# A change to a kernel

A Trainium2 kernel in raw Bass. Each change is traced through the code before it is run; then its result is given, and at the end why.

## The inputs

The reference program's inputs, by name, type and shape:

~~~text
L0_attn_emb: float32 [4, 1024, 128]
L0_attn_Wa_w: float32 [8, 128, 128]
L0_attn_Wa_b: float32 [8, 128]
L0_attn_Wb_w: float32 [8, 128, 128]
L0_attn_Wb_b: float32 [8, 128]
L0_attn_C_w: float32 [8, 128, 128]
L0_attn_C_b: float32 [8, 128]
L0_attn_D_w: float32 [128, 128]
L0_attn_D_b: float32 [128]
L0_attn_Wout_w: float32 [128, 128]
L0_attn_Wout_b: float32 [128]
L0_attn_hn_g: float32 [8, 128]
L0_attn_hn_b: float32 [8, 128]
L0_attn_head_w: float32 [8]
L0_attn_ffn1_w: float32 [512, 128]
L0_attn_ffn1_b: float32 [512]
L0_attn_ffn2_w: float32 [128, 512]
L0_attn_ffn2_b: float32 [128]
L0_attn_proj_w: float32 [128, 128]
L0_attn_proj_b: float32 [128]
L0_attn_norm_g: float32 [128]
L0_attn_norm_b: float32 [128]
L0_ffn_Wfc_s: float32 [128, 512]
L0_ffn_bfc_s: float32 [512]
L0_ffn_Wproj_s: float32 [512, 128]
L0_ffn_bproj_s: float32 [128]
L0_ffn_Wr: float32 [128, 8]
L0_ffn_Wfc: float32 [8, 128, 512]
L0_ffn_bfc: float32 [8, 512]
L0_ffn_Wproj: float32 [8, 512, 128]
L0_ffn_bproj: float32 [8, 128]
L1_attn_Wq: float32 [128, 128]
L1_attn_bq: float32 [128]
L1_attn_Wk: float32 [128, 128]
L1_attn_bk: float32 [128]
L1_attn_Wv: float32 [128, 128]
L1_attn_bv: float32 [128]
L1_attn_Wo: float32 [128, 128]
L1_attn_bo: float32 [128]
L1_ffn_W1: float32 [512, 128]
L1_ffn_b1: float32 [512]
L1_ffn_W2: float32 [128, 512]
L1_ffn_b2: float32 [128]
~~~

## The kernel

This version passes the check below. Parts that the changes do not touch are left out, as marked.

~~~python
from contextlib import ExitStack
import concourse.bass as bass
from concourse import mybir
F32 = mybir.dt.float32
F32R = mybir.dt.float32r
F16 = mybir.dt.float16
U32 = mybir.dt.uint32
I32 = mybir.dt.int32
ACT = mybir.ActivationFunctionType
ALU = mybir.AluOpType
AX_X = mybir.AxisListType.X
P = 128
EPS = 1e-5
class Steps:
    def __init__(self, eng, sem, apart):
        self.apart = apart
        self.eng, self.sem, self.total, self.turn, self.n = eng, sem, 0, 0, 0
    def done(self, ins):
        ins.then_inc(self.sem, 1)
        self.n += 1
    def wait(self):
        self.eng.wait_ge(self.sem, self.total + self.turn + self.n)
    def link(self, ins):
        self.done(ins)
        self.wait()
    def link_apart(self, ins):
        self.link(ins)
        self.eng.sem_inc(self.apart, 1)
# ... lines 29 to 38 left out
    def at(self, name, n, m=None):
        if m is None:
            return self.sems[name], self.run * self.totals[name] + n
        return self.sems[name][m], self.run * self.totals[name][m] + n
def macaron_kernel(nc, t):
    E = P
    TOKENS, _ = t["x"].shape
    BATCHES = 4
    TB = 4
    TW = TB * P
    TILES = TOKENS // TW
    BLOCKS = TOKENS // P
    MLPS = t["w_mlp"].shape[0]
    EXPERTS = MLPS - 1
# ... lines 53 to 57 left out
    TOP = 2
    assert TW * TILES == TOKENS and SEQ == 2 * TW
    ROWS = TOKENS
    LISTED = TOP * TOKENS // TW + EXPERTS - 1
    with ExitStack() as ctx:
        def sb(name, shape, dt=F32):
            return ctx.enter_context(nc.sbuf_tensor(name, shape, dt))
        def sem(name):
            return ctx.enter_context(nc.semaphore(name))
        bank = [ctx.enter_context(nc.psum_tensor(f"bank{n}", [P, TW], F32)) for n in range(8)]
        xs = nc.dram_tensor("xs", [TOKENS, E], F32, kind="Internal").ap()
        ys = nc.dram_tensor("ys", [LISTED * TW, E], F32, kind="Internal").ap()
        wq = nc.dram_tensor("wq", [EXPERTS, 2, P, 2 * HC * P], F32, kind="Internal").ap()
        X = sb("X", [P, BLOCKS, E])
# ... lines 72 to 74 left out
        got = sb("got", [P, 2, TOP, TB, E])
# ... lines 76 to 88 left out
        at = [0]
# ... lines 90 to 95 left out
        rows = sb("rows_sb", [P, t["rows"].shape[0]])
        woutb_row, projb_row, ng_row, nb_row = (rows[:, P * n:P * n + P] for n in range(4))
        head_w = rows[:, 8 * P:8 * P + NH]
        ident = sb("ident", [P, P])
# ... lines 100 to 105 left out
        block_no = sb("block_no", [P, LISTED, EXPERTS])
# ... lines 107 to 111 left out
        before = sb("before", [P, P])
# ... lines 113 to 120 left out
        xT_all = sb("xT", [P, TILES, TW])
        xT = xT_all[:, 0]
        hid = sb("hid", [P, HC, TW])
        hid_hi = sb("hid_hi", [P, 2 * HC, TW], F32R)
        hid_lo = sb("hid_lo", [P, 2 * HC, TW], F32R)
        xh = sb("xh", [P, 2, TW], F32R)
        xl = sb("xl", [P, 2, TW], F32R)
        x_hi, x_lo = xh[:, 0], xl[:, 0]
        acc = sb("acc", [P, TW])
        part = sb("part", [P, TW])
        gate_b = sb("gate_b", [P, 2, TW])
        c_dma = sem("weights_loaded")
        x_dma = [sem(f"x_loaded_{n}") for n in range(3)]
        const_ready = sem("const_ready")
        phase_done = sem("phase_done")
        stored = sem("stored")
        dve_steps_sem, pool_steps_sem, act_steps_sem = sem("dve_step"), sem("pool_step"), sem("act_step")
# ... lines 138 to 143 stand in the diff
        def turn(pe, out, src):
            for b in range(TB):
                ins = nc.tensor.transpose(out[:, b * P:(b + 1) * P], src(b), ident[:])
            return ins
# ... lines 148 to 150 left out
        XIN, YOUT = 4, 4
        xin = spare_all[:, 0:XIN].rearrange("p a (b e) -> p a b e", b=TB)
        y_out = spare_all[:, XIN:XIN + YOUT]
# ... lines 154 to 157 left out
        top, top_at = (sb(k, [P, TOP, BLOCKS]) for k in ("top", "top_at"))
# ... lines 159 to 161 left out
        at_place = gate_b[:, 1].rearrange("p (k n e) -> p k n e", k=TOP, e=EXPERTS)
        lead = sb("lead", [P, BLOCKS])
        half_tanh = sb("half_tanh", [P, BLOCKS])
        gain_of = sb("gain_of", [P, TOP, BLOCKS])
        pick = sb("pick", [P, TOP, BLOCKS, EXPERTS])
        picks_r = sb("picks_r", [P, BLOCKS * EXPERTS], F32R)
        newly, upto, base = (a.rearrange("p n e -> p (n e)").rearrange("p (e n) -> p e n", e=EXPERTS) for a in for_while[5:])
        place = sb("place", [P, BLOCKS, EXPERTS])
        spot_f, spot_n, spot_hi, spot_lo = (sb(k, [P, TOP * BLOCKS]) for k in ("spot_f", "spot_n", "spot_hi", "spot_lo"))
        COLUMNS = LISTED * TB
        UNITS = TOP * TILES
        marks_lo = sb("marks_lo", [P, 2, TB, P], F16)
        marks_hi = sb("marks_hi", [P, 2, TB, COLUMNS], F16)
        column_no16 = sb("column_no16", [P, P], F16)
        row_f, row_over, row_free = (sb(k, [P, COLUMNS]) for k in ("row_f", "row_over", "row_free"))
        list_row = sb("list_row", [P, COLUMNS], U32)
        y_slots = sb("y_slots", [P, TOP, BLOCKS], U32)
# ... lines 179 to 184 stand in the diff
        is_of = sb("is_of", [P, LISTED, EXPERTS])
        tab_f = sb("tab_f", [P, LISTED])
        tab = sb("tab", [P, LISTED], I32)
        wide = sb("wide", [P, LISTED, HC, EXPERTS])
        b_up_of = sb("b_up_of", [P, LISTED, HC])
        b_dn_of = sb("b_dn_of", [P, LISTED])
        shared_in = sem("shared_in")
        raw_in = [sem(f"raw_in_{n}") for n in range(2)]
        wq_stored = [sem(f"wq_stored_{n}") for n in range(WRING)]
        w_hi_ready, w_lo_ready = sem("w_hi_ready"), sem("w_lo_ready")
        NBLK = TILES + LISTED
        STEPS = NBLK * HC
        SHARED = TILES * HC
        LAG, SHARED_LAG = HC, HC - 1
        RING = 2 * HC
        TAIL = 2 * HC
        assert HC == 4
        moe_totals = dict(
# ... lines 203 to 213 stand in the diff
        FIRST_MARKS = 2 * HC
        ROWS_AT = FIRST_MARKS + 2 * (UNITS - 1) // 3 + 2
        def units_at(n):
            return [u for u in range(UNITS) if FIRST_MARKS + 2 * u // 3 == n]
# ... lines 218 to 229 left out
        def down_at(n):
            m = n - SHARED_LAG
            return m if 0 <= m < SHARED else n - LAG if SHARED + LAG <= n < STEPS + LAG else None
        def hi_by_dve(n):
            return n >= SHARED and n % HC == 1
        def moe_pe(pe, s, first):
# ... lines 236 to 257 left out
            def take(j):
                pe.wait_ge(*s.at("xin_in", 16 * TB * (j // XIN + 1), j % XIN))
                if j > 0:
                    pe.wait_ge(*s.at("x_lo_ready", j))
                turn(pe, bank[7], lambda b: xin[:, j % XIN, b]).then_inc(s["taken"], 1)
            def up(n):
# ... lines 264 to 267 left out
                if j >= 0 and c == 0:
                    pe.wait_ge(*s.at("x_lo_ready", j + 1))
                    pe.wait_ge(*s.at("up_in", 16 * (j // WRING + 1), j % WRING))
                if ups_before(n) > 0:
                    pe.wait_ge(*s.at("gelu_done", ups_before(n)))
                if j < 0:
                    nc.tensor.matmul(out[:], w_shared[:, 0, c * P:(c + 1) * P], xT_all[:, k], start=True, stop=True).then_inc(s["up_done"], 1)
# ... lines 275 to 277 left out
                nc.tensor.matmul(out[:], w_up(j, 0, c), xl[:, j % 2], start=False, stop=True).then_inc(s["up_done"], 1)
            def down(n):
# ... lines 280 to 283 left out
                if j < 0:
                    pe.wait_ge(*s.at("gelu_done", n + 1))
# ... lines 286 to 290 left out
                pe.wait_ge(*s.at("lo_done", n - SHARED + 1))
# ... lines 292 to 326 left out
        def moe_act(act, s, first):
# ... lines 328 to 340 left out
            def take(j):
                act.wait_ge(*s.at("taken", j + 1))
                if j >= 2:
                    act.wait_ge(*s.at("up_done", (TILES + j - 1) * HC))
                nc.scalar.copy(xh[:, j % 2], bank[7][:]).then_inc(s["x_hi_ready"], 1)
            def gelu(n):
                k, c = n // HC, n % HC
                if k == TILES and c == 0:
                    act.wait_ge(*s.at("table_ready", 2))
                act.wait_ge(*s.at("up_done", n + 1))
                if HC <= n < SHARED + HC:
                    act.wait_ge(*s.at("down_done", n - HC + 1))
                if n >= SHARED + HC:
                    act.wait_ge(*s.at("lo_done", n - SHARED - HC + 1))
                if n >= SHARED + RING:
                    act.wait_ge(*s.at("down_done", n - RING + 1))
                bias = b_up[:, c:c + 1] if k < TILES else b_up_of[:, k - TILES, c:c + 1]
                if n >= SHARED and not hi_by_dve(n):
                    nc.scalar.activation(hid_hi[:, n % RING], bank[up_bank(n)][:], ACT.Gelu_apprx_tanh, bias=bias)
                nc.scalar.activation(hid[:, n % HC], bank[up_bank(n)][:], ACT.Gelu_apprx_tanh, bias=bias).then_inc(s["gelu_done"], 1)
            def step(n):
# ... lines 362 to 364 left out
                if n < STEPS:
# ... lines 366 to 375 left out
            for n in range(STEPS + TAIL):
                step(n)
                if first and weights_at(n) is not None:
                    split_weights(weights_at(n))
# ... lines 380 to 385 stand in the diff
                   allow_small_or_imprecise_dtypes=True).then_inc(const_ready, 1)
            g.iota(free_row[:], [[0, 1]], base=-TOKENS // 2, channel_multiplier=TOKENS // P,
                   allow_small_or_imprecise_dtypes=True).then_inc(const_ready, 1)
            steps.link(g.memset(not_first[:], 1.0))
            g.memset(not_first[:, :, 0:1], 0.0).then_inc(const_ready, 1)
        def moe_pool(pool, steps, s, first):
# ... lines 392 to 397 left out
            def fetch_rows(j):
                if j == 0:
                    pool.wait_ge(*s.at("rows_ready", 1))
                    pool.wait_ge(*s.at("xn_stored", 16 * TILES))
                if j >= XIN:
                    pool.wait_ge(*s.at("taken", j - XIN + 1))
                pool.wait_ge(*s.at("up_done", HC * (TILES + j - 3) + 2))
# ... lines 405 to 410 left out
                find_rstd(i)
            if first:
                late_consts(g, steps)
# ... lines 414 to 430 stand in the diff
            nc.gpsimd.indirect_dma_start(out=rows_of(i, ring)[:, k, b], out_offset=None, in_=ys,
                                         in_offset=bass.IndirectOffsetOnAxis(ap=y_slots[:, k, n:n + 1], axis=0))\
                .then_inc(s["fetched"][i % ring], 16)
        def moe_combine(dve, steps, s, i, ring):
            v = nc.vector
            dve.wait_ge(*s.at("fetched", 16 * TOP * TB * (i // ring + 1), i % ring))
            for k in range(TOP):
                for b in range(TB):
                    n = i * TB + b
                    ins = v.scalar_tensor_tensor(X[:, n], rows_of(i, ring)[:, k, b], gain_of[:, k, n:n + 1], X[:, n], ALU.mult, ALU.add)
                steps.link(ins)
            dve.sem_inc(s["combined"], 1)
        def moe_dve(dve, steps, s, first):
            v = nc.vector
            def find_stats(i):
                if i > 0:
                    dve.wait_ge(*s.at("stats_ready", i))
                for b in range(TB):
                    ins = v.bn_stats(stats[:, b], X[:, i * TB + b])
# ... lines 450 to 453 left out
            def normalize(i):
                dve.wait_ge(*s.at("rstd_ready", i + 1))
                for n in range(i * TB, (i + 1) * TB):
                    ins = v.tensor_scalar(xn_all[:, n], X[:, n], mv_all[:, n, 0:1], rstd_all[:, n:n + 1], ALU.subtract, ALU.mult)
                ins.then_inc(s["xn_ready"], 1)
            def route():
                by_token = bank[2][:, 0:BLOCKS * EXPERTS].rearrange("p (n e) -> p n e", e=EXPERTS)
                of_rank = lambda a: a.unsqueeze(2).broadcast_to([P, BLOCKS, EXPERTS])
                fall = falling[:].unsqueeze(1).broadcast_to([P, BLOCKS, EXPERTS])
                dve.wait_ge(*s.at("logits_in", TILES))
                for k in range(TOP):
                    of = by_token if k == 0 else rest
                    steps.link(v.tensor_reduce(top[:, k], of, AX_X, ALU.max))
                    steps.link(v.tensor_tensor(equal, of, of_rank(top[:, k]), ALU.is_equal))
                    steps.link(v.tensor_tensor(ranked, equal, fall, ALU.mult))
                    steps.link(v.tensor_reduce(top_at[:, k], ranked, AX_X, ALU.max))
# ... lines 470 to 474 left out
                v.tensor_tensor(lead[:], top[:, 0], top[:, 1], ALU.subtract).then_inc(s["lead_ready"], 1)
            def find_spots():
# ... lines 477 to 482 left out
                steps.done(v.tensor_tensor(base, upto, newly, ALU.subtract))
                steps.link(v.tensor_tensor(over[:], upto[:, :, BLOCKS - 1:BLOCKS].broadcast_to([P, EXPERTS, TILES]), block_starts[:], ALU.is_gt))
                steps.link(v.tensor_reduce(blocks_of[:], over[:], AX_X, ALU.add))
                steps.link(v.tensor_tensor_scan(ends[:], every[:, 0:EXPERTS], blocks_of[:], 0.0, ALU.mult, ALU.add))
                steps.link(v.tensor_tensor(begins[:], ends[:], blocks_of[:], ALU.subtract))
                steps.link(v.scalar_tensor_tensor(upto, along(begins[:]), float(TW), base, ALU.mult, ALU.add))
                steps.link(v.tensor_tensor(place[:], bank[6][:, W:].rearrange("p (n e) -> p n e", e=EXPERTS),
                                           upto.rearrange("p e n -> p n e"), ALU.add))
                steps.link(v.tensor_tensor(at_place, pick[:], place[:].unsqueeze(1).broadcast_to([P, TOP, BLOCKS, EXPERTS]), ALU.mult))
                steps.link(v.tensor_reduce(spot_f[:].rearrange("p (k n) -> p k n", k=TOP), at_place, AX_X, ALU.add))
# ... lines 493 to 495 left out
                steps.link(v.scalar_tensor_tensor(spot_lo[:], spot_hi[:], -float(P), spot_f[:], ALU.mult, ALU.add))
                v.tensor_copy(y_slots[:].rearrange("p k n -> p (k n)"), spot_f[:]).then_inc(s["spots_ready"], 1)
# ... lines 498 to 506 left out
            def keep_rows():
                dve.wait_ge(*s.at("marks_in", UNITS))
                marks = bank[6][:, TW - COLUMNS:]
                steps.done(v.tensor_scalar(row_over[:], marks, 0.0, None, ALU.is_gt))
                steps.link(v.tensor_scalar(row_free[:], marks, 0.0, free_row[:, 0:1], ALU.is_equal, ALU.mult))
                steps.link(v.scalar_tensor_tensor(row_f[:], marks, float(TOKENS // 2), row_over[:], ALU.add, ALU.subtract))
                steps.link(v.tensor_tensor(row_f[:], row_f[:], row_free[:], ALU.add))
                v.tensor_copy(list_row[:], row_f[:]).then_inc(s["rows_ready"], 1)
            def find_experts():
                by_block = [P, LISTED, EXPERTS]
                steps.link(v.tensor_tensor(past[:], block_no[:], ends[:].unsqueeze(1).broadcast_to(by_block), ALU.is_ge))
                steps.link(v.tensor_reduce(expert_of[:], past[:], AX_X, ALU.add))
                steps.done(v.tensor_tensor(is_of[:], expert_no[:].unsqueeze(1).broadcast_to(by_block),
# ... lines 520 to 525 stand in the diff
                for c in range(HC):
                    ins = v.tensor_tensor(wide[:, :, c], is_of[:], up_of[:, c].unsqueeze(1).broadcast_to(by_block), ALU.mult)
                steps.link(ins)
                steps.link(v.tensor_reduce(b_up_of[:], wide[:], AX_X, ALU.add))
                steps.link(v.tensor_tensor(past[:], is_of[:], b_dn[:, 1:].unsqueeze(1).broadcast_to(by_block), ALU.mult))
                v.tensor_reduce(b_dn_of[:], past[:], AX_X, ALU.add).then_inc(s["table_ready"], 1)
# ... lines 532 to 535 left out
            def split_weights(m):
                dve.wait_ge(w_hi_ready, m + 1)
                dst = wr[:, m % WRING]
                v.tensor_tensor(dst[:, :, 1], halves(stage[:, m % 2]), dst[:, :, 0].bitcast(F32), ALU.subtract).then_inc(w_lo_ready, 1)
            def rest_of_x(j):
                dve.wait_ge(*s.at("x_hi_ready", j + 1))
                if j >= 2:
                    dve.wait_ge(*s.at("up_done", (TILES + j - 1) * HC))
                v.tensor_tensor(xl[:, j % 2], bank[7][:], xh[:, j % 2].bitcast(F32), ALU.subtract).then_inc(s["x_lo_ready"], 1)
            def split_hidden(n):
                dve.wait_ge(*s.at("gelu_done", n + 1))
# ... lines 547 to 549 left out
                v.tensor_tensor(hid_lo[:, q], hid[:, n % HC], hid_hi[:, q].bitcast(F32), ALU.subtract).then_inc(s["lo_done"], 1)
            def evict(k):
# ... lines 552 to 554 left out
                if k == TILES:
                    dve.wait_ge(*s.at("table_ready", 2))
                v.tensor_scalar(y_f[k % 2], bank[3 + k % 2][:], b_dn_of[:, k - TILES:k - TILES + 1], None, ALU.add)\
                    .then_inc(s["evicted"], 1)
            def finish(k):
                dve.wait_ge(*s.at("back_in", k + 1))
                if k < TILES:
                    tile = X[:, k * TB:(k + 1) * TB].rearrange("p b e -> p (b e)")
                    v.scalar_tensor_tensor(tile, bank[5][:], 0.5, tile, ALU.mult, ALU.add).then_inc(s["finished"], 1)
                else:
                    j = k - TILES
                    if j >= YOUT:
                        dve.wait_ge(*s.at("y_stored", 16 * (j // YOUT), j % YOUT))
                    v.tensor_copy(y_out[:, j % YOUT], bank[5][:]).then_inc(s["finished"], 1)
            def step(n):
# ... lines 570 to 574 left out
                if SHARED <= n < STEPS:
# ... lines 576 to 601 left out
            if first:
                dve.wait_ge(const_ready, CONSTS)
            find_spots()
            for n in range(HC, STEPS + TAIL):
# ... lines 606 to 609 left out
                    split_weights(weights_at(n))
                for u in units_at(n):
                    mark(u)
                if n == ROWS_AT - 3:
# ... lines 614 to 619 stand in the diff
            sp.wait_ge(*s.at("xn_ready", i + 1))
            sp.dma_start(xs[i * TW:(i + 1) * TW].rearrange("(b p) e -> p b e", p=P), xn_all[:, i * TB:(i + 1) * TB])\
                .then_inc(s["xn_stored"], 16)
        def moe_sp(sp, s, first):
            if not first:
                for i in range(TILES):
                    store_xn(sp, s, i)
            sp.wait_ge(*s.at("table_ready", 1))
            if first:
                for m in range(WRING):
                    sp.wait_ge(wq_stored[m], 32 * len(range(m, EXPERTS, WRING)))
            def load_up(j):
                if j >= WRING:
                    sp.wait_ge(*s.at("up_done", (TILES + j - WRING + 1) * HC))
                e = sp.value_load(tab[0:1, j:j + 1], min_val=0, max_val=EXPERTS - 1)
                sp.dma_start(wr[:, j % WRING, 0].rearrange("p l n -> p (l n)").bitcast(F32),
                             wq[bass.ds(e, 1), 0].rearrange("a p n -> p (a n)")).then_inc(s["up_in"][j % WRING], 16)
            def load_dn(j):
                if j >= WRING:
                    sp.wait_ge(*s.at("down_done", (TILES + j - WRING + 1) * HC))
                e = sp.value_load(tab[0:1, j:j + 1], min_val=0, max_val=EXPERTS - 1)
                sp.dma_start(wr[:, j % WRING, 1].rearrange("p l n -> p (l n)").bitcast(F32),
                             wq[bass.ds(e, 1), 1].rearrange("a p n -> p (a n)")).then_inc(s["dn_in"][j % WRING], 16)
            def store_y(j):
                sp.wait_ge(*s.at("finished", TILES + j + 1))
                sp.dma_start(ys[j * TW:(j + 1) * TW].rearrange("(b p) e -> p b e", p=P),
                             y_out[:, j % YOUT].rearrange("p (b e) -> p b e", b=TB)).then_inc(s["y_stored"][j % YOUT], 16)
# ... lines 647 to 649 left out
            for j in range(LISTED + 3):
                if j + 2 < LISTED:
                    load_up(j + 2)
                if 2 <= j + 1 < LISTED:
# ... lines 654 to 663 left out
        def setup_pe_at(pe, piece):
            if piece == 1:
                pe.wait_ge(setup_dve, 1)
                nc.tensor.matmul(bank[6][:, 0:P], head_bias[:].broadcast_to([P, P]), wout, start=True, stop=True).then_inc(setup_pe, 1)
# ... lines 668 to 676 left out
        def setup_dve_at(dve, steps, piece):
# ... lines 678 to 693 left out
            if piece in (2, 3):
# ... lines 695 to 697 left out
                v.tensor_tensor(half, half, bank[6][:], ALU.subtract).then_inc(setup_dve, 1)
            if piece == 4:
# ... lines 700 to 705 left out
                v.tensor_reduce(mags2[:, 1:2], scratch, AX_X, ALU.add).then_inc(setup_dve, 1)
# ... lines 707 to 745 left out
        def mix_sems():
            return {k: sem(f"mix_{k}") for k in (
# ... lines 748 to 759 left out
        def mix_pe(pe, s):
# ... lines 761 to 779 left out
            def project_head(q):
                i, h = divmod(q, NH)
                if h == 0:
                    pe.wait_ge(s["x_lo_ready"], i + 1)
# ... lines 784 to 798 left out
            def dx_of(i):
                pe.wait_ge(s["x_lo_ready"], i + 1)
# ... lines 801 to 805 left out
            def base(i):
# ... lines 807 to 817 left out
            def up(i, n):
                pe.wait_ge(s["uT_ready"], i + 1)
                for c in (2 * n, 2 * n + 1):
                    if c == 0 and i + 2 < TILES:
                        pe.wait_ge(s["x_lo_ready"], i + 3)
# ... lines 823 to 841 left out
            pe.wait_ge(s["rows_ready"], 1)
# ... lines 843 to 869 left out
        def mix_act(act, s):
# ... lines 871 to 904 left out
            def keep_x(i):
                act.wait_ge(s["xn_turned"], i + 1)
                nc.scalar.copy(xh[:, i % 2], bank[7][:]).then_inc(s["x_hi_ready"], 1)
# ... lines 908 to 954 left out
        def mix_pool(pool, steps, s, moe):
# ... lines 956 to 979 left out
            def add_head(q):
# ... lines 981 to 983 left out
                if q > 0:
                    pool.wait_ge(s["added"], q)
                pool.wait_ge(s["share_ready"], q + 1)
# ... lines 987 to 993 stand in the diff
                tile, before_it, two_before = mix_tiles(n)
                if 0 <= n - 3 < HEADS:
                    add_head(n - 3)
# ... lines 997 to 1002 left out
                for m in ((2 * n, 2 * n + 1) if n < FETCH_LEAD else (n + FETCH_LEAD,)):
                    if m < (TILES - 2) * TOP * TB:
                        moe_fetch(pool, moe, 2 + m // (TOP * TB), m % (TOP * TB), FETCHED)
        def mix_dve(dve, steps, s, moe):
            v = nc.vector
            def combine(i, k):
                if k == 0:
                    dve.wait_ge(*moe.at("fetched", 16 * TOP * TB * (i // FETCHED + 1), i % FETCHED))
                for b in range(TB):
                    n = i * TB + b
                    ins = v.scalar_tensor_tensor(X[:, n], rows_of(i, FETCHED)[:, k, b], gain_of[:, k, n:n + 1], X[:, n],
                                                 ALU.mult, ALU.add)
                steps.link(ins)
                if k == TOP - 1:
                    dve.sem_inc(moe["combined"], 1)
            def x_stats(i):
                for b in range(TB):
                    ins = v.bn_stats(stats[:, b], X[:, i * TB + b])
                if i > 0:
                    dve.wait_ge(s["rstd_ready"], i)
                steps.link(ins)
                for b in range(TB):
                    ins = v.bn_aggr(mv[:, b], stats[:, b])
                ins.then_inc(s["stats_ready"], 1)
            def rest_of_x(i):
                dve.wait_ge(s["x_hi_ready"], i + 1)
                v.tensor_tensor(xl[:, i % 2], bank[7][:], xh[:, i % 2].bitcast(F32), ALU.subtract).then_inc(s["x_lo_ready"], 1)
# ... lines 1030 to 1048 left out
            def carry_head(q):
                i, h = divmod(q, NH)
                if i % 2 == 0:
                    dve.wait_ge(s["hs_ready"], q + 1)
                    steps.done(v.tensor_copy(carry[:, h:h + 1], hs[:, q % 2, TW - 1:TW]))
# ... lines 1054 to 1075 left out
            def u_of(i):
                dve.wait_ge(s["un_ready"], i + 1)
                steps.link(v.tensor_tensor(u[:], u[:], ng_row.unsqueeze(1).broadcast_to([P, TB, P]), ALU.mult))
                v.tensor_tensor(u[:], u[:], z[i % 2], ALU.add).then_inc(s["u_ready"], 1)
            def add_to_x(i):
# ... lines 1081 to 1086 stand in the diff
            for k in range(2):
                ins = v.tensor_copy(mix_hi[:, k], rows_at[k])
            steps.link(ins)
            for k in range(2):
                ins = v.scalar_tensor_tensor(mix_rows[:, k].rearrange("r (b e) -> r b e", e=P),
                                             rows_at[k].unsqueeze(1).broadcast_to([2, TB, P]), ident[0:2, 1:2],
                                             mix_hi[:, k].bitcast(F32).unsqueeze(1).broadcast_to([2, TB, P]), ALU.mult, ALU.subtract)
            ins.then_inc(s["rows_ready"], 1)
# ... lines 1095 to 1103 stand in the diff
                tile, before_it, two_before = mix_tiles(n)
                add_at = 1 if n < NH else 0
                if phase in (add_at, add_at + 1) and n // NH + 1 < TILES:
                    combine(tile + 1, phase - add_at)
                if phase == H_AT and two_before is not None:
# ... lines 1109 to 1120 left out
                if phase == add_at + 1 and n // NH + 1 < TILES:
                    x_stats(tile + 1)
# ... lines 1123 to 1127 left out
            dve.sem_inc(phase_done, 1)
# ... lines 1129 to 1131 left out
        assert HALF == TW and TB == 4
        ADD_ROWS, STATS_1, TURN_1, UP_1, DOWN_1, BACK_1, TURN_LA, VK, QS, CHUNK_0 = range(10)
        KEEP_Y, OUT, NORM_3, TURN_3, UP_3, DOWN_3, BACK_3 = range(CHUNK_0 + TB, CHUNK_0 + TB + 7)
        BEATS = TB * (TILES - 1) + BACK_3 + 1
        def tile_at(beat, lag):
            i, rest = divmod(beat - lag, TB)
            return i if rest == 0 and 0 <= i < TILES else None
        def chunk_at(beat):
            g = beat - CHUNK_0
# ... lines 1141 to 1149 left out
        bias_rows = hid_hi[0:2, 0:4]
        bias_hi = hid_hi[0:2, 4]
        bias_sign = hid_hi[0:2, 5, 0:P]
# ... lines 1153 to 1162 left out
        def l1_sems():
            ln = ("stats_ready", "rstd_ready", "xn_ready", "xn_turned")
            ff = ("x_hi", "x_lo", "up_in", "up_out", "down_in", "down_out", "back_in", "tile_done")
            s = {k: [sem(f"l1_{k}_{n}") for n in range(3)] for k in ln}
            s |= {k: [sem(f"l1_{k}_0"), None, sem(f"l1_{k}_2")] for k in ff}
            return s | {k: sem(f"la_{k}") for k in (
# ... lines 1169 to 1173 left out
        def l1_pe(pe, s):
# ... lines 1175 to 1198 left out
            def ff_down(i, n):
                out = bank[ff_down_bank[n]]
                if n == 0:
                    pe.wait_ge(s["up_out"][0], i * HC + 3)
                    for c in range(HC):
                        pe.wait_ge(s["lo_done"], i * HC + c + 1)
# ... lines 1205 to 1250 left out
            def turn_y(g):
# ... lines 1252 to 1259 left out
                nc.tensor.matmul(blk(bank[3], b), y_tok[:, b], ident[:], start=(n == 0), stop=True,
                                 skip_group_check=True).then_inc(s["y_in"], 1)
            def out(i):
                pe.wait_ge(s["yT_out"], i + 1)
# ... lines 1264 to 1272 stand in the diff
                if g is not None:
                    sums(g)
                if here(OUT) is not None:
                    out(here(OUT))
# ... lines 1277 to 1298 left out
                    ff_turn(here(TURN_1), 0)
                if here(TURN_LA) is not None:
                    take(here(TURN_LA), 1, bank[4])
                if here(VK) is not None:
                    project(here(VK), V)
                    project(here(VK), K)
        def l1_act(act, s):
            def normalize(i, n):
                act.wait_ge(s["rstd_ready"][n], i + 1)
                if i > 0:
                    act.wait_ge(s["xn_turned"][n], i)
                for b in range(TB):
                    ins = nc.scalar.activation(ln_xn[n][:, b], X[:, i * TB + b], ACT.Identity, bias=ln_shift[n][:, b:b + 1],
# ... lines 1312 to 1345 left out
            for beat in range(BEATS):
                here = lambda lag: tile_at(beat, lag)
# ... lines 1348 to 1366 left out
                if here(DOWN_1) is not None:
                    keep_down(here(DOWN_1), 0)
                if here(TURN_1) is not None:
                    keep_x(here(TURN_1), 0)
                if here(TURN_LA) is not None:
                    keep_x(here(TURN_LA), 1)
                if here(VK) is not None:
                    keep_projection(here(VK), V)
                    keep_projection(here(VK), K)
        def l1_pool(pool, steps, s, moe):
            g = nc.gpsimd
            def consts():
                g.memset(tri, 1.0)
                steps.link(g.memset(same_head, 1.0))
                g.affine_select(tri, tri, [[1, P]], ALU.is_ge, 0.0, base=0, channel_multiplier=-1).then_inc(s["consts"], 1)
                sh = same_head.rearrange("n (h d) -> n h d", d=HD)
                steps.link(g.affine_select(sh, sh, [[-HD, LH], [0, HD]], ALU.is_ge, 0.0, base=0, channel_multiplier=1))
                g.affine_select(sh, sh, [[HD, LH], [0, HD]], ALU.is_ge, 0.0, base=HD - 1, channel_multiplier=-1).then_inc(s["consts"], 1)
# ... lines 1385 to 1392 left out
            def products(c):
# ... lines 1394 to 1396 left out
                for h in range(2):
# ... lines 1398 to 1401 left out
                    v_of = la_tok[i % 2][V][:, b, heads].rearrange("t (h p) -> t h p", p=HD).unsqueeze(3).broadcast_to(by_head)
                    k_of = la_tok[i % 2][K][:, b, heads].rearrange("t (h n) -> t h n", n=HD).unsqueeze(2).broadcast_to(by_head)
                    g.tensor_tensor(kv[c % 2][:, h].rearrange("t (h p n) -> t h p n", p=HD, n=HD), v_of, k_of, ALU.mult)\
                        .then_inc(s["kv_ready"], 1)
# ... lines 1406 to 1411 stand in the diff
                    products(chunk_at(beat + 1))
                ahead, part_no = divmod(2 * beat + TOP * TB // 2, TOP * TB)
                if beat > STATS_1 and ahead + 1 < TILES:
                    for n in (part_no, part_no + 1):
                        moe_fetch(pool, moe, ahead + 1, n, FETCHED_WIDE)
                if here(BACK_1) is not None:
                    root(here(BACK_1), 1)
                if here(STATS_1) is not None:
                    root(here(STATS_1), 0)
# ... lines 1421 to 1427 stand in the diff
            def find_stats(i, n):
                if i > 0:
                    dve.wait_ge(s["rstd_ready"][n], i)
                for b in range(TB):
                    ins = v.bn_stats(ln_stat[n][:, b], X[:, i * TB + b])
# ... lines 1433 to 1436 left out
            def rest_of_hidden(i):
                for c in range(HC):
                    dve.wait_ge(s["up_out"][0], i * HC + c + 1)
                    v.tensor_tensor(hid_parts[1][:, c], ff_hid[0][c], hid_parts[0][:, c].bitcast(F32), ALU.subtract)\
                        .then_inc(s["lo_done"], 1)
            def rest_of_x(i, n):
                dve.wait_ge(s["x_hi"][n], i + 1)
                v.tensor_tensor(ff_lo[n], bank[ff_turn_bank[n]][:], ff_hi[n].bitcast(F32), ALU.subtract).then_inc(s["x_lo"][n], 1)
            def ff_add(i, n):
                dve.wait_ge(s["back_in"][n], i + 1)
                tile = X[:, i * TB:(i + 1) * TB].rearrange("p b e -> p (b e)")
                v.scalar_tensor_tensor(tile, bank[ff_back_bank[n]][:], 0.5, tile, ALU.mult, ALU.add).then_inc(s["tile_done"][n], 1)
                dve.wait_ge(s["tile_done"][n], i + 1)
            def read_out(g):
# ... lines 1451 to 1457 left out
                for h in range(2):
                    heads = slice(h * HALF // HD, (h + 1) * HALF // HD)
                    q_of = la_tok[i % 2][Q][:, b, heads].rearrange("t (h n) -> t h n", n=HD).unsqueeze(2).broadcast_to(by_head)
# ... lines 1461 to 1465 left out
                v.tensor_reduce(y_tok[:, b].rearrange("t (h f) -> t h f", h=2), qz[:].rearrange("t h (f n) -> t h f n", n=HD),
                                AX_X, ALU.add).then_inc(s["y_ready"], 1)
# ... lines 1468 to 1472 left out
                v.tensor_tensor(state[:, n % 2], bank[2][:, 0:P], same_head, ALU.mult).then_inc(s["s_out"], 1)
            def add_tile(i):
                dve.wait_ge(s["o_in"], i + 1)
# ... lines 1476 to 1494 stand in the diff
                if here(BACK_1) is not None:
                    ff_add(here(BACK_1), 0)
# ... lines 1497 to 1502 stand in the diff
                if here(TURN_1) is not None:
                    rest_of_x(here(TURN_1), 0)
                if here(BACK_3) is not None:
# ... lines 1506 to 1510 left out
                if here(ADD_ROWS) is not None:
                    moe_combine(dve, steps, moe, here(ADD_ROWS), FETCHED_WIDE)
        def l1_sp(sp, s):
            x_out = t["out"].rearrange("(n p) d -> p n d", p=P)
            for i in range(TILES):
                sp.wait_ge(s["tile_done"][2], i + 1)
                sp.dma_start(x_out[:, i * TB:(i + 1) * TB], X[:, i * TB:(i + 1) * TB]).then_inc(stored, 16)
            sp.wait_ge(stored, 16 * TILES)
        moe_s = [Signals(moe_sems, moe_totals, run) for run in range(2)]
# ... lines 1520 to 1526 stand in the diff
            def load_raw(e):
                if e >= 2:
                    sp.wait_ge(w_lo_ready, e - 1)
                sp.dma_start(stage[:, e % 2], t["w_mlp"][e + 1]).then_inc(raw_in[e % 2], 16)
            def store_parts(e):
                sp.wait_ge(w_lo_ready, e + 1)
                for h in range(2):
                    sp.dma_start(wq[e, h], wr[:, e % WRING, h].rearrange("p l n -> p (l n)").bitcast(F32))\
                        .then_inc(wq_stored[e % WRING], 16)
            sp.dma_start(X[:, 0:TB], x_in[:, 0:TB]).then_inc(x_dma[0], 16)
            sp.dma_start(cols[:], t["cols"]).then_inc(cols_dma, 16)
            sp.dma_start(X[:, TB:4 * TB], x_in[:, TB:4 * TB]).then_inc(x_dma[1], 16)
            sp.dma_start(X[:, 4 * TB:BLOCKS], x_in[:, 4 * TB:]).then_inc(x_dma[2], 16)
            sp.dma_start(w_shared[:].rearrange("p h n -> p (h n)"), t["w_mlp"][0]).then_inc(shared_in, 16)
            load_raw(0)
            load_raw(1)
            sp.dma_start(rows[:], t["rows"].partition_broadcast(P)).then_inc(early_dma, 16)
            for dst, name in early_loads:
                sp.dma_start(dst[:], t[name]).then_inc(early_dma, 16)
            for i in range(TILES):
                store_xn(sp, moe_s[0], i)
            for e in range(2, EXPERTS):
                load_raw(e)
                store_parts(e - 2)
            store_parts(EXPERTS - 2)
# ... lines 1552 to 1557 stand in the diff
            l1_sp(sp, l1_s)
        @block.gpsimd
        def _(pool):
            steps = Steps(pool, pool_steps_sem, waits_apart)
            g = nc.gpsimd
            g.memset(neg_half[:], -0.5).then_inc(const_ready, 1)
            steps.link(g.memset(ident[:], 0.0))
            g.affine_select(ident[:], ident[:], [[-1, P]], ALU.not_equal, 1.0, base=0, channel_multiplier=1).then_inc(const_ready, 1)
            g.iota(falling[:], [[-1, EXPERTS]], base=EXPERTS, channel_multiplier=0,
                   allow_small_or_imprecise_dtypes=True).then_inc(const_ready, 1)
            g.iota(expert_no[:], [[1, EXPERTS]], base=0, channel_multiplier=0,
                   allow_small_or_imprecise_dtypes=True).then_inc(const_ready, 1)
            g.iota(column_no[:], [[1, P]], base=0, channel_multiplier=0,
                   allow_small_or_imprecise_dtypes=True).then_inc(const_ready, 1)
            g.iota(token_no[:, 0:BLOCKS // 2], [[P, BLOCKS // 2]], base=-TOKENS // 2, channel_multiplier=1,
                   allow_small_or_imprecise_dtypes=True).then_inc(const_ready, 1)
            g.memset(ones[:], 1.0 / P).then_inc(const_ready, 1)
            g.memset(every[:], 1.0).then_inc(const_ready, 1)
# ... lines 1576 to 1586 stand in the diff
            pe.wait_ge(const_ready, CONSTS_FIRST)
            pe.wait_ge(cols_dma, 16)
            moe_pe(pe, moe_s[0], True)
            pe.wait_ge(phase_done, 1)
            pe.wait_ge(c_dma, LATE)
            mix_pe(pe, mix_s[0])
            pe.wait_ge(phase_done, 2)
            moe_pe(pe, moe_s[1], False)
            pe.wait_ge(phase_done, 3)
            l1_pe(pe, l1_s)
        @block.scalar
        def _(act):
            steps = Steps(act, act_steps_sem, waits_apart)
            act.wait_ge(cols_dma, 16)
            moe_act(act, moe_s[0], True)
            act.wait_ge(phase_done, 1)
            act.wait_ge(c_dma, LATE)
            mix_act(act, mix_s[0])
            act.wait_ge(phase_done, 2)
            moe_act(act, moe_s[1], False)
            act.wait_ge(phase_done, 3)
            l1_act(act, l1_s)
        @block.vector
        def _(dve):
            steps = Steps(dve, dve_steps_sem, waits_apart)
            dve.wait_ge(const_ready, CONSTS_FIRST)
            dve.wait_ge(cols_dma, 16)
            moe_dve(dve, steps, moe_s[0], True)
            dve.wait_ge(phase_done, 1)
            dve.wait_ge(c_dma, LATE)
            mix_dve(dve, steps, mix_s[0], moe_s[0])
            dve.wait_ge(phase_done, 2)
            moe_dve(dve, steps, moe_s[1], False)
            dve.wait_ge(phase_done, 3)
            l1_dve(dve, steps, l1_s, moe_s[1])
def kernel(**inputs):
# ... lines 1623 to 1634 left out
    laid = {
# ... lines 1636 to 1643 left out
        "rows": np.concatenate([att("Wout_b"), att("proj_b"), att("norm_g"), att("norm_b"), la("bq"), la("bk"), la("bv"), la("bo"), att("head_w")]),
# ... lines 1645 to 1652 left out
    got = run_bass_kernel_spmd(nc, [arrays], core_ids=[0]).results[0]["out_x"]
    return got.reshape(a["L0_attn_emb"].shape)
~~~

## The check

Each version is built for the chip and then run in the instruction-level simulator with its race detector on. The run must end, and the outputs must be finite and agree with the reference within bounds. A version can fail by a data race, a semaphore race, a deadlock, NaN or inf, wrong values, a read of memory that it has not written, or a refusal by the build. The simulator fills memory that was never written with NaN and refuses most reads of bytes that still belong to an earlier tile.

## Change 1, to the kernel above

~~~diff
--- before.py
+++ after.py
@@ -138,6 +138,7 @@
         waits_apart = sem("waits_apart")
         setup_pe, setup_dve = sem("setup_pe"), sem("setup_dve")
         cols_dma, early_dma = sem("cols_loaded"), sem("setup_weights_loaded")
+        ys_filled = sem("ys_filled")
         early_loads = [(t1, "w1"), (t2, "w2"), (squares, "squares")]
         late_loads = [(wa, "wa"), (wb, "wb"), (cw, "cw"), (f1, "f1"), (f2, "f2")]
         EARLY, LATE = 16 * (len(early_loads) + 1), 16 * len(late_loads)
@@ -179,6 +180,10 @@
         over = sb("over", [P, EXPERTS, TILES])
         blocks_of = sb("blocks_of", [P, EXPERTS])
         ends = sb("ends", [P, EXPERTS])
+        store_no = sb("store_no", [P, YOUT, -(-LISTED // YOUT)])
+        stores = sb("stores", [P, YOUT])
+        filled = sb("filled", [P, YOUT, -(-LISTED // YOUT)])
+        stores_of = sb("stores_of", [P, YOUT], I32)
         begins = sb("begins", [P, EXPERTS])
         past = sb("past", [P, LISTED, EXPERTS])
         expert_of = sb("expert_of", [P, LISTED])
@@ -203,11 +208,11 @@
             stats_ready=TILES, rstd_ready=TILES, xn_ready=TILES, turned=TILES, xT_ready=TILES, logits_in=TILES, picked=1,
             places_in=1, lead_ready=1, tanh_ready=1, spots_ready=1, marked=UNITS,
             marks_in=UNITS, rows_ready=1, xn_stored=16 * TILES,
-            table_ready=2, taken=LISTED, x_hi_ready=LISTED, x_lo_ready=LISTED, up_done=STEPS, gelu_done=STEPS, lo_done=STEPS - SHARED,
+            table_ready=2, stores_known=1, taken=LISTED, x_hi_ready=LISTED, x_lo_ready=LISTED, up_done=STEPS, gelu_done=STEPS, lo_done=STEPS - SHARED,
             down_done=STEPS, evicted=NBLK, back_in=NBLK, finished=NBLK, combined=TILES)
         moe_totals |= {k: [per * len(range(m, LISTED, ring)) for m in range(ring)] for k, ring, per in (
             ("xin_in", XIN, 16 * TB), ("up_in", WRING, 16), ("dn_in", WRING, 16), ("y_stored", YOUT, 16))}
-        FETCHED, FETCHED_WIDE = 2, 6
+        FETCHED, FETCHED_WIDE = 2, TILES
         moe_totals["fetched"] = [16 * TOP * TB * TILES // FETCHED] * FETCHED + [0] * (FETCHED_WIDE - FETCHED)
         moe_sems = {k: [sem(f"moe_{k}_{m}") for m in range(len(n))] if isinstance(n, list) else sem(f"moe_{k}")
                     for k, n in moe_totals.items()}
@@ -380,6 +385,8 @@
         def late_consts(g, steps):
             g.iota(block_starts[:], [[0, EXPERTS], [TW, TILES]], base=0, channel_multiplier=0,
                    allow_small_or_imprecise_dtypes=True).then_inc(const_ready, 1)
+            g.iota(store_no[:], [[1, YOUT], [YOUT, -(-LISTED // YOUT)]], base=0, channel_multiplier=0,
+                   allow_small_or_imprecise_dtypes=True).then_inc(const_ready, 1)
             g.iota(block_no[:], [[1, LISTED], [0, EXPERTS]], base=0, channel_multiplier=0,
                    allow_small_or_imprecise_dtypes=True).then_inc(const_ready, 1)
             g.iota(token_no[:, BLOCKS // 2:], [[P, BLOCKS // 2]], base=1, channel_multiplier=1,
@@ -414,17 +421,24 @@
             for j in range(LISTED):
                 fetch_rows(j)
         def rows_of(i, ring):
-            if ring == FETCHED:
-                return got[:, i % ring]
+            if i < FETCHED or ring == FETCHED:
+                return got[:, i % FETCHED]
             units = wr[:].rearrange("p r h l n -> p (r h l) n").bitcast(F32)
-            return units[:, 2 * (i % ring):2 * (i % ring) + 2].rearrange("p k (b e) -> p k b e", b=TB)
+            at = 2 * (i - FETCHED)
+            return units[:, at:at + 2].rearrange("p k (b e) -> p k b e", b=TB)
+        LEAST = TOP * TILES
+        def moe_rows_stored(pool, s):
+            pool.wait_ge(*s.at("stores_known", 1))
+            for m in range(YOUT):
+                most = s.at("y_stored", 16 * len(range(m, LISTED, YOUT)), m)[1]
+                count = pool.value_load(stores_of[0:1, m:m + 1], min_val=s.at("y_stored", 16 * (LEAST // YOUT), m)[1], max_val=most)
+                pool.wait_ge(s["y_stored"][m], count)
+                pool.sem_inc(waits_apart, 1)
         def moe_fetch(pool, s, i, part_no, ring):
             k, b = part_no // TB, part_no % TB
             if part_no == 0:
                 if i == 0:
-                    pool.wait_ge(*s.at("spots_ready", 1))
-                    for m in range(YOUT):
-                        pool.wait_ge(*s.at("y_stored", 16 * len(range(m, LISTED, YOUT)), m))
+                    moe_rows_stored(pool, s)
                 if i >= ring:
                     pool.wait_ge(*s.at("combined", i - ring + 1))
             n = i * TB + b
@@ -520,6 +534,13 @@
                                            expert_of[:].unsqueeze(2).broadcast_to(by_block), ALU.is_equal))
                 steps.link(v.tensor_scalar(tab_f[:], expert_of[:], float(EXPERTS - 1), None, ALU.min))
                 v.tensor_copy(tab[:], tab_f[:]).then_inc(s["table_ready"], 1)
+            def find_stores():
+                last = ends[:, EXPERTS - 1:EXPERTS].unsqueeze(2).broadcast_to([P, YOUT, -(-LISTED // YOUT)])
+                steps.link(v.tensor_tensor(filled[:], last, store_no[:], ALU.is_gt))
+                steps.link(v.tensor_reduce(stores[:], filled[:], AX_X, ALU.add))
+                for m in range(YOUT):
+                    ins = v.tensor_scalar(stores_of[:, m:m + 1], stores[:, m:m + 1], 16.0, float(s.at("y_stored", 0, m)[1]), ALU.mult, ALU.add)
+                ins.then_inc(s["stores_known"], 1)
             def find_biases():
                 by_block = [P, LISTED, EXPERTS]
                 up_of = b_up[:, HC:].rearrange("p (e c) -> p c e", c=HC)
@@ -614,6 +635,7 @@
                     find_experts()
                 if n == ROWS_AT + 2:
                     find_biases()
+                    find_stores()
             dve.wait_ge(*s.at("finished", NBLK))
             dve.sem_inc(phase_done, 1)
         def store_xn(sp, s, i):
@@ -987,7 +1009,7 @@
                 g.tensor_tensor(z[i % 2], z[i % 2], share[:, q % 2], ALU.add).then_inc(s["added"], 1)
             for n in range(2 * TOP * TB):
                 moe_fetch(pool, moe, n // (TOP * TB), n % (TOP * TB), FETCHED)
-                if n == TOP * TB - 1:
+                if n == TOP * TB + TB - 1:
                     x_root(0)
             for n in range(MIX_SLOTS):
                 phase = n % NH
@@ -1081,6 +1103,9 @@
                 dve.wait_ge(s["y_in"], i + 1)
                 tile = X[:, i * TB:(i + 1) * TB]
                 v.tensor_tensor(tile, bank[6][:].rearrange("p (b e) -> p b e", b=TB), tile, ALU.add).then_inc(s["tile_done"], 1)
+            combine(0, 0)
+            combine(0, 1)
+            x_stats(0)
             steps.link(v.memset(no_carry[:], 0.0))
             rows_at = (zrow[0:2], projb_row[0:2])
             v.tensor_scalar(mix_sign, ident[0:2, 1:2].broadcast_to([2, P]), 2.0, -1.0, ALU.mult, ALU.add)
@@ -1095,9 +1120,6 @@
             dve.wait_ge(s["w_hi_ready"], 3)
             for w, parts in ((wa[:], wa_parts), (wb[:], wb_parts), (dw, dw_parts)):
                 v.tensor_tensor(parts[1], w, parts[0].bitcast(F32), ALU.subtract).then_inc(s["w_lo_ready"], 1)
-            combine(0, 0)
-            combine(0, 1)
-            x_stats(0)
             rest_of_x(0)
             for n in range(MIX_SLOTS):
                 phase = n % NH
@@ -1264,9 +1286,10 @@
                 if i > 0:
                     pe.wait_ge(s["up_out"][2], (i - 1) * HC + 3)
                 by_token(bank[5], wo, 3, yT_la).then_inc(s["o_in"], 1)
-            pe.wait_ge(s["consts"], 2)
-            pe.wait_ge(s["rows_ready"], 1)
             for beat in range(BEATS):
+                if beat == VK:
+                    pe.wait_ge(s["consts"], 2)
+                    pe.wait_ge(s["rows_ready"], 1)
                 g = chunk_at(beat)
                 here = lambda lag: tile_at(beat, lag)
                 turned = chunk_at(beat - 1)
@@ -1406,6 +1429,9 @@
             consts()
             for n in range(TOP * TB):
                 moe_fetch(pool, moe, 0, n, FETCHED_WIDE)
+            for n in range(TB):
+                moe_fetch(pool, moe, 1, n, FETCHED_WIDE)
+            pool.wait_ge(phase_done, 3)
             for beat in range(BEATS):
                 here = lambda lag: tile_at(beat, lag)
                 if chunk_at(beat + 1) is not None:
@@ -1421,7 +1447,7 @@
                 if here(OUT) is not None:
                     root(here(OUT), 2)
                 if beat == STATS_1:
-                    for n in range(TOP * TB):
+                    for n in range(TB, TOP * TB):
                         moe_fetch(pool, moe, 1, n, FETCHED_WIDE)
         def l1_dve(dve, steps, s, moe):
             v = nc.vector
@@ -1476,19 +1502,21 @@
                 tile = X[:, i * TB:(i + 1) * TB].rearrange("p b e -> p (b e)")
                 v.tensor_tensor(tile, bank[5][:], tile, ALU.add).then_inc(s["la_done"], 1)
                 dve.wait_ge(s["la_done"], i + 1)
-            rows4 = rows[0:2, 4 * P:8 * P].rearrange("r (k e) -> r k e", e=P)
-            hi4 = bias_hi.rearrange("r (k e) -> r k e", e=P)
-            steps.link(v.tensor_copy(bias_hi, rows[0:2, 4 * P:8 * P]))
-            v.tensor_scalar(bias_sign, ident[0:2, 1:2].broadcast_to([2, P]), 2.0, -1.0, ALU.mult, ALU.add)
-            for k in range(4):
-                ins = v.scalar_tensor_tensor(bias_rows[:, k].rearrange("r (b e) -> r b e", e=P),
-                                             rows4[:, k:k + 1].broadcast_to([2, TB, P]), ident[0:2, 1:2],
-                                             hi4[:, k:k + 1].bitcast(F32).broadcast_to([2, TB, P]), ALU.mult, ALU.subtract)
-            ins.then_inc(s["rows_ready"], 1)
-            dve.wait_ge(s["consts"], 2)
+            def keep_biases():
+                rows4 = rows[0:2, 4 * P:8 * P].rearrange("r (k e) -> r k e", e=P)
+                hi4 = bias_hi.rearrange("r (k e) -> r k e", e=P)
+                steps.link(v.tensor_copy(bias_hi, rows[0:2, 4 * P:8 * P]))
+                v.tensor_scalar(bias_sign, ident[0:2, 1:2].broadcast_to([2, P]), 2.0, -1.0, ALU.mult, ALU.add)
+                for k in range(4):
+                    ins = v.scalar_tensor_tensor(bias_rows[:, k].rearrange("r (b e) -> r b e", e=P),
+                                                 rows4[:, k:k + 1].broadcast_to([2, TB, P]), ident[0:2, 1:2],
+                                                 hi4[:, k:k + 1].bitcast(F32).broadcast_to([2, TB, P]), ALU.mult, ALU.subtract)
+                ins.then_inc(s["rows_ready"], 1)
             for beat in range(BEATS):
                 g = chunk_at(beat)
                 here = lambda lag: tile_at(beat, lag)
+                if beat == CHUNK_0:
+                    dve.wait_ge(s["consts"], 2)
                 if g is not None:
                     read_out(g)
                     keep_state(g)
@@ -1497,6 +1525,8 @@
                     find_stats(here(BACK_1), 1)
                 if here(STATS_1) is not None:
                     find_stats(here(STATS_1), 0)
+                if beat == STATS_1:
+                    keep_biases()
                 if here(OUT) is not None:
                     add_tile(here(OUT))
                     find_stats(here(OUT), 2)
@@ -1520,7 +1550,7 @@
         mix_s = [mix_sems()]
         l1_s = l1_sems()
         block = ctx.enter_context(nc.Block())
-        CONSTS_FIRST, CONSTS = 9, 14
+        CONSTS_FIRST, CONSTS = 9, 15
         @block.sync
         def _(sp):
             x_in = t["x"].rearrange("(n p) d -> p n d", p=P)
@@ -1552,6 +1582,8 @@
             store_parts(EXPERTS - 1)
             for dst, name in late_loads:
                 sp.dma_start(dst[:], t[name]).then_inc(c_dma, 16)
+            sp.dma_start(ys[LEAST * TW:].rearrange("(b p) e -> p b e", p=P), X[:, 0:(LISTED - LEAST) * TB]).then_inc(ys_filled, 16)
+            sp.wait_ge(ys_filled, 16)
             moe_sp(sp, moe_s[0], True)
             sp.wait_ge(phase_done, 2)
             moe_sp(sp, moe_s[1], False)
@@ -1576,11 +1608,9 @@
             pool.wait_ge(const_ready, 8)
             g.affine_select(before[:], every[:], [[1, P]], ALU.is_ge, 0.0, base=-1, channel_multiplier=-1).then_inc(const_ready, 1)
             moe_pool(pool, steps, moe_s[0], True)
-            pool.wait_ge(phase_done, 1)
             mix_pool(pool, steps, mix_s[0], moe_s[0])
             pool.wait_ge(phase_done, 2)
             moe_pool(pool, steps, moe_s[1], False)
-            pool.wait_ge(phase_done, 3)
             l1_pool(pool, steps, l1_s, moe_s[1])
         @block.tensor
         def _(pe):
~~~

### Trace

1. Diff inventory.
- New semaphore `ys_filled`. New SBUF tiles `store_no`, `stores`, `filled` and `stores_of`.
- New signal `stores_known=1`. `FETCHED_WIDE` goes from 6 to `TILES`.
- `late_consts` gains one iota, and `CONSTS` goes from 14 to 15.
- `rows_of` is remapped: tiles 0 and 1 use `got`, later ones use `wr`.
- `moe_rows_stored` replaces the full `y_stored` waits with counts loaded into registers.
- `find_stores` is added on DVE after `find_biases`.
- In mix, `x_root(0)` moves to n=11, and `combine(0,*)` and `x_stats(0)` move to the front of the DVE stream.
- In l1, PE waits move to beat VK, Pool fetches before `phase_done` 3, `keep_biases` moves to STATS_1, and the DVE wait on `consts` moves to CHUNK_0.
- SP gains a DMA from `X` to `ys[LEAST * TW:]` with a wait.
- Pool loses its `phase_done` 1 wait. Its `phase_done` 3 wait moves inside `l1_pool`.

2. Sizes. `SEQ == 2 * TW`, and four batches suggest TILES=8 and BLOCKS=32. LEAST is 16. `by_token` takes BLOCKS*EXPERTS columns of a 512-column bank, and `place` reads `bank[6][:, W:]`, which fits EXPERTS=8. Then LISTED=16+7=23. Store slots get 6, 6, 6 and 5 stores. The new tiles take 96+16+96+16 bytes per partition, which is small growth.

3. Do the const counts agree? One iota was added, each with one increment, and `CONSTS` rose by one. It follows the early group, so `pool.wait_ge(const_ready, 8)` and `CONSTS_FIRST` of 9 see the same increments. `dve.wait_ge(const_ready, CONSTS)` stands before `find_spots`, hence before `find_stores` reads `store_no`. This holds.

4. Is `find_stores` right? `store_no[m, q]` is m+4q. Comparing the last `ends` with it and summing over q counts the filled blocks in slot m. For 21 filled blocks the counts are 6, 5, 5 and 5. Times 16 plus the run's base gives 96, 80, 80 and 80 for run 0. The two reductions are linked. The four `tensor_scalar` instructions write separate columns, and the last carries the increment; DVE is strict FIFO. The minimum in `value_load`, 16*(16//4)=64, fits, because at least 16 blocks are filled. Four values fit `stores_of[P, YOUT]`.

5. Does the gather read stored rows? `y_slots` names places in filled blocks, and each slot's wait covers its filled stores. Within one slot, `finish` waits `y_stored` 16*(j//4) before rewriting `y_out`, and the store waits `finished`, so stores in one slot are serial. A count of 80 therefore means the first five have landed. `spots_ready` is no longer waited on, but `find_spots` precedes `find_stores` in DVE's stream, with linked steps and the `rows_ready` work between. The rows used are stored.

6. `rows_of` with eight tiles: tile 7 takes units 10 and 11 of `wr`. The old ring of 6 also reached units 10 and 11, so the last index is unchanged. Tiles 0 and 1 use `got` before `phase_done` 3. `mix_dve` combined the last use of `got` before `phase_done` 2, which Pool waits for. The `fetched` totals for slots 2 to 7 are 0, as they start fresh in l1. Fetches into `wr` start only after Pool's `phase_done` 3.

7. Does the moved mix start deadlock? DVE's `combine(0, 0)` needs the eight fetches of tile 0. Pool issues them without waiting on DVE's mix work. `x_root(0)` comes after 12 fetches, and its statistics follow `combine(0, 1)`. No cycle appears.

8. l1 order: PE waits `rows_ready` at VK=7, and DVE issues `keep_biases` at STATS_1=1. Pool issues `consts()` before its fetches. No cycle. What `tri` and `same_head` share with the second MoE's buffers is in left-out lines, so their earlier write cannot be judged.

9. The fill DMA. Its source is `X[:, 0:(LISTED - LEAST) * TB]`, or `X[:, 0:28]`, tiles 0 to 6. Who writes those bytes? `finish(k)` for k<TILES does: `v.scalar_tensor_tensor(tile, bank[5][:], 0.5, tile, ...)`. SP issues the fill after `store_parts(EXPERTS - 1)`, whose wait is `w_lo_ready`. Does a `finish` wait for `ys_filled`? Only SP waits on it.

10. By numbers, shared tile k has its down steps at n=4k+3 to 4k+6, so `finish(k)` comes after n=4k+6. SP's `load_up(0)` follows the fill, and PE's routed `up(32)` waits `up_in`. So DVE work behind `gelu_done` 33 is ordered after the fill. Finishes before the last `split_weights` are ordered before it. Those between the last split and step 32 have no edge with the fill's read. `weights_at` is left out, but SP must store all parts before the routed blocks, so a split ending well before 32 leaves some tiles there. This is a likely race, not fully proven.

11. The stores that Pool no longer awaits. Before, every `y_stored` total was reached before a fetch, hence before `combine`. With 21 filled blocks, blocks 21 and 22 (slots 1 and 2) still go through `store_y`, reading `y_out[:, 1]` and `y_out[:, 2]` and writing `ys`. DVE's `phase_done` follows `finished` NBLK, which is DVE's own copy and not the DMA.

12. Follow slot 1 into run 1. `finish` for j=1 fails `if j >= YOUT`, so it writes `y_out[:, 1]` with no `y_stored` wait. The run-0 store of block 21 reads those bytes, and no printed wait on `y_stored` covers it before that write. That SP has issued the store does not show that its DMA has completed. The Trainium skill's DMA engines page says two DMAs are not ordered by sharing a queue, so a run-1 store to `ys` block 21 must have a semaphore too. It does: its slot's earlier waits need the run-0 total plus run-1 counts. The j=1 write to `y_out` has no `y_stored` wait.

13. The gather also names the whole of `ys` as `in_=ys` while blocks 21 and 22 may still be written. By real rows they are disjoint. A detector that counts the whole source would see another conflict, and the fill of the tail of `ys` hints that the whole source may be counted. That is unknown behaviour and carries little weight.

14. Ranking. The fill's read of `X` against `finish` comes first in run 0. The unawaited tail stores against the next writes of `y_out` come later, when fewer than 23 blocks are filled. Both are likely unordered accesses to the same SBUF bytes. Values would probably still be right, since only rows of filled blocks are selected, and their stores are awaited. A pass needs `weights_at` to end late and the tail stores to be ordered by unseen lines. The forecast is a data race.

Verdict before the run: it fails with a data race (chance of passing: 27 in 100).

### Result

The version failed with a data race.

~~~text
RaceCondition: Single-core race (core 0)
READ(X) without proper synchronization with prior op WRITE(X) which is DVE instruction #226, but this READ is only synchronized with DVE instructions through #209. The current op is SDMA packets on HWDGE queue of SP (qSPDynamicHW) engines 0,1,2,3,4,5,6,7,8,9,10,11,12,13,14,15 (#45 on engine 0).
Prior Instruction I-12926 : DVE TensorScalarPtr wait:S[moe_back_in]>=2 out=[dt.float32@X_set+512:[[4096, 128], [1, 512]]] in=[dt.float32@bank5_set:[[512, 128], [1, 512]], 0.5, dt.float32@X_set+512:[[4096, 128], [1, 512]]] op0=AluOpType.mult reverse0=False op1=AluOpType.add reverse1=False apply_transpose=False is_tensor_scalar_addr=False is_scalar_tensor_tensor=True is_tensor_tensor_scan=False negate_second_output=False  update:S[moe_finished]++1
Current Instruction I-120 :  SP DMACopy out=[dt.float32@ys_set+1048576:[[128, 128], [16384, 28], [1, 128]]] in=[dt.float32@X_set:[[4096, 128], [128, 28], [1, 128]]] queue=qSPDynamicHW mode=Copy oob_is_err=True cce_op=AluOpType.bypass single_packet=False ant_dge_precooked=True  update:S[ys_filled]+=16
~~~

## Trying a fix

Steps 9 and 10 found it: the read is I-120, 28 blocks of `X`; the write is `finish(1)`, I-12926, DVE #226, past the ordered #209. The fill needs finite bytes nobody rewrites: `x_in`. Steps 11 and 12's unawaited tail stores need a wait before `phase_done`.

~~~diff
--- before.py
+++ after.py
@@ -638,4 +638,6 @@
                     find_stores()
             dve.wait_ge(*s.at("finished", NBLK))
+            for m in range(YOUT):
+                dve.wait_ge(*s.at("y_stored", 16 * len(range(m, LISTED, YOUT)), m))
             dve.sem_inc(phase_done, 1)
         def store_xn(sp, s, i):
@@ -1583,5 +1585,5 @@
             for dst, name in late_loads:
                 sp.dma_start(dst[:], t[name]).then_inc(c_dma, 16)
-            sp.dma_start(ys[LEAST * TW:].rearrange("(b p) e -> p b e", p=P), X[:, 0:(LISTED - LEAST) * TB]).then_inc(ys_filled, 16)
+            sp.dma_start(ys[LEAST * TW:].rearrange("(b p) e -> p b e", p=P), x_in[:, 0:(LISTED - LEAST) * TB]).then_inc(ys_filled, 16)
             sp.wait_ge(ys_filled, 16)
             moe_sp(sp, moe_s[0], True)
~~~

The input tensor is only read, so the fill has no writer to meet, and its shape stays 128 by 28 by 128. The new DVE waits follow `finished`, so SP can still issue every store, and Pool still fetches on its shorter counts. The remaining risks are the gather naming all of `ys` beside a tail store, and the early writes of `consts()` into buffers declared in left-out lines. A pass is more likely than not. Chance of passing: 70 in 100.

The patched version passed the check.

The run confirms the cure, though not on a chip: the fill now reads `x_in`, which no printed line writes. "unawaited" rests partly on SP's left-out lines 654 to 663, and no run tested the `y_stored` waits alone. Placed before `phase_done`, they likely order more than needed: every engine that waits there is held until the tail stores land, so that overlap is given up. Pool's early fetches in mix remain.

## Why change 1 failed

The rule, from the message, is that a read must be synchronized with the prior write. An earlier signal from the same engine does not cover that engine's later instructions. Before the change, SP had no fill to issue, so no such read of `X` stood beside the in-place adds in `finish`.

The fill only reads `X` and so leaves it correct. Whatever mix of old and new values it copies is finite, and gathers select only rows of filled blocks, whose stores are awaited. By the code, this pair would be objected to by the checker only; not run on a chip.

The trace in hindsight. The forecast of a data race was right, and steps 9 and 10 decided it. The message settles step 10's doubt, which rested on the left-out `weights_at`. Its shapes also confirm the guesses of TILES 8, LISTED 23 and LEAST 16.

Step 4 is false in "The two reductions are linked": they are one comparison (`ALU.is_gt`) and one `tensor_reduce`.

The fault in steps 11 and 12 was not reached by the failing run. The patched version shuts it out, since DVE waits for every `y_stored` total before `phase_done`, and so before run 1 writes `y_out`. Step 13's worry did not show: the patched version passed with the gather still naming all of `ys` and no added wait between it and the tail stores.

To carry over. When a change adds a DMA that only needs finite filler, look up every write to its source. Check that each is ordered; for a compute write by another engine than the one that issues the DMA, as here, either the issuing engine waits on a signal that covers the write, not merely on some earlier signal of the writing engine, or the write waits for the DMA's completion. A source that nothing writes needs no such wait.
